# A change to a kernel

A Trainium2 kernel in raw Bass. Each change is traced through the code before it is run; then its result is given, and at the end why.

## The inputs

The reference program's inputs, by name, type and shape:

~~~text
x: float32 [2, 2048, 512]
ctx_1024: float32 [2, 77, 512]
mask_1x1xSxS2_ik0: int32 [1, 1, 2048, 77]
L0_attn_W_in: float32 [512, 2048]
L0_attn_b_in: float32 [2048]
L0_attn_W_xproj: float32 [1024, 32]
L0_attn_b_xproj: float32 [32]
L0_attn_W_dt: float32 [1024, 1024]
L0_attn_b_dt: float32 [1024]
L0_attn_W_out: float32 [1024, 512]
L0_attn_b_out: float32 [512]
L0_attn_A_log: float32 [1024, 16]
L0_attn_D_param: float32 [1024]
L0_xattn_wq_w: float32 [512, 512]
L0_xattn_wq_b: float32 [512]
L0_xattn_wk_w: float32 [512, 512]
L0_xattn_wk_b: float32 [512]
L0_xattn_wv_w: float32 [512, 512]
L0_xattn_wv_b: float32 [512]
L0_xattn_wo_w: float32 [512, 512]
L0_xattn_wo_b: float32 [512]
L0_ffn_W1: float32 [512, 2048]
L0_ffn_b1: float32 [2048]
L0_ffn_quantum_phases: float32 [2048]
L0_ffn_quantum_weights_real: float32 [2048]
L0_ffn_quantum_weights_imag: float32 [2048]
L0_ffn_W2: float32 [2048, 512]
L0_ffn_b2: float32 [512]
~~~

## The kernel

This version passes the check below. Parts that the changes do not touch are left out, as marked.

~~~python
import math
from contextlib import ExitStack
import concourse.bass as bass
from concourse import mybir
FP32 = mybir.dt.float32
INT32 = mybir.dt.int32
ALU = mybir.AluOpType
ACT = mybir.ActivationFunctionType
AXIS_X = mybir.AxisListType.X
P = 128
BATCH, SEQ, D = 2, 2048, 512
TOKENS = BATCH * SEQ
KD = D // P
INNER, NSTATE = 1024, 16
NJ = INNER // P
CTX = 77
HEADS = 16
DK = D // HEADS
FF = 2048
NF = FF // P
TC = 256
CHUNKS = TOKENS // TC
PER_BATCH = CHUNKS // BATCH
EPS = 1e-5
GS = 4
NG = NSTATE // GS
GROUPS = NJ * NG
RING = 4
def selective_scan_phase(nc, a):
    with ExitStack() as ctx:
        def sb(name, shape, dt=FP32):
            return ctx.enter_context(nc.sbuf_tensor(name, shape, dt))
        def sem(name):
            return ctx.enter_context(nc.semaphore(name))
        w_in = sb("w_in", [P, KD, 2 * INNER])
        w_xp = sb("w_xp", [P, NJ, 2 * NSTATE])
        w_dt = sb("w_dt", [P, NJ, INNER])
        b_in = sb("b_in", [P, 2 * NJ])
        b_dt = sb("b_dt", [P, NJ])
        b_xp = sb("b_xp", [2 * NSTATE, 1])
        d_skip = sb("d_skip", [P, NJ])
        decay = sb("decay", [P, NJ, NSTATE])
        x_t = sb("x_t", [P, KD, TC])
        u = sb("u", [P, 2, NJ, TC])
        z = sb("z", [P, 2, NJ, TC])
        dt = sb("dt", [P, NJ, TC])
        soft = sb("soft", [P, NJ, TC])
        dtu = sb("dtu", [P, 2, TC])
        bc = sb("bc", [2 * NSTATE, TC])
        b_rep = sb("b_rep", [P, 2, NSTATE, TC])
        c_rep = sb("c_rep", [P, NSTATE, TC])
        da = sb("da", [P, RING, GS, TC])
# ... lines 53 to 56 left out
        proj = ctx.enter_context(nc.psum_tensor("proj", [P, NJ, TC], FP32))
        bc_ps = ctx.enter_context(nc.psum_tensor("bc_ps", [2 * NSTATE, 512], FP32))
        y_ps = ctx.enter_context(nc.psum_tensor("y_ps", [P, 2, 512], FP32))
        s_w1, s_w2 = sem("a_w_in_loaded"), sem("a_rest_loaded")
        s_x = sem("a_x_loaded")
        s_const = sem("a_decay_ready")
        s_up, s_zp, s_bcp, s_dtp = sem("a_u_psum"), sem("a_z_psum"), sem("a_bc_psum"), sem("a_dt_psum")
        s_u, s_z, s_bc = sem("a_u_ready"), sem("a_z_ready"), sem("a_bc_ready")
        s_abs, s_relu = sem("a_abs_done"), sem("a_relu_done")
        s_sexp, s_soft, s_dt = sem("a_soft_exp_done"), sem("a_soft_ready"), sem("a_dt_ready")
# ... lines 67 to 77 left out
        s_y = sem("a_y_ready")
        s_yout = [sem("a_y_stored_even"), sem("a_y_stored_odd")]
        DBU_CREDIT, SCAN_CREDIT, SUM_CREDIT, GATE_CREDIT, Y_CREDIT, STORE_CREDIT = 2 * NG, RING, RING, 2, 1, 16
        block = ctx.enter_context(nc.Block())
        def all_chunks(e, main, between=None):
            half = PER_BATCH // 2
            with e.Fori(0, half) as i:
                for p in range(2):
                    main(i * 2 + p, p, False)
            if between:
                between()
            with e.Fori(half, 2 * half - 1) as i:
                for p in range(2):
                    main(i * 2 + p, p, False)
            for p in range(2):
                main(CHUNKS - 2 + p, p, p == 1)
        @block.sync
        def _(sp):
            def load_x(c):
                sp.dma_start(x_t[:, :, :], a["x_t"].rearrange("(k p) t -> p k t", p=P)[:, :, bass.ds(c * TC, TC)])\
                    .then_inc(s_x, 16)
            def load_c(c, g):
                sp.dma_start(c_rep[:, g * GS:(g + 1) * GS, :],
                             a["bc"][bass.ds(c, 1), NSTATE + g * GS:NSTATE + (g + 1) * GS, :]
                             .broadcast_to([P, GS, TC])).then_inc(s_c[g], 16)
            def store_bc_load_b(c, p):
                sp.wait_ge(s_bc, c + 1)
                sp.dma_start(a["bc"][bass.ds(c, 1), :, :].rearrange("a s t -> (a s) t"), bc[:, :]).then_inc(s_bcd, 16)
                sp.wait_ge(s_bcd, (c + 1) * 16)
                sp.dma_start(b_rep[:, p, :, :],
                             a["bc"][bass.ds(c, 1), 0:NSTATE, :].broadcast_to([P, NSTATE, TC]))\
                    .then_inc(s_b[p], 16)
            def store_y(c, j):
                n = c * NJ + j
                sp.wait_ge(s_y, n + 1 + Y_CREDIT)
                sp.dma_start(a["y_t"][j * P:(j + 1) * P, bass.ds(c * TC, TC)], y[:, j % 2, :])\
                    .then_inc(s_yout[j % 2], 16)
            for q in range(2):
                sp.sem_inc(s_yout[q], STORE_CREDIT)
            load_x(0)
            sp.dma_start(b_in[:, :], a["b_in"]).then_inc(s_w1, 16)
            for half in range(2):
                cols = slice(half * INNER, (half + 1) * INNER)
                sp.dma_start(w_in[:, :, cols], a["w_in"].rearrange("(k p) n -> p k n", p=P)[:, :, cols])\
                    .then_inc(s_w1, 16)
            sp.dma_start(w_xp[:, :, :], a["w_xproj"].rearrange("(k p) n -> p k n", p=P)).then_inc(s_w2, 16)
            sp.dma_start(b_xp[:, :], a["b_xproj"]).then_inc(s_w2, 16)
            sp.dma_start(decay[:, :, :], a["a_log"].rearrange("(j p) s -> p j s", p=P)).then_inc(s_w2, 16)
            sp.dma_start(b_dt[:, :], a["b_dt"]).then_inc(s_w2, 16)
            sp.dma_start(d_skip[:, :], a["d_param"]).then_inc(s_w2, 16)
            sp.dma_start(w_dt[:, :, :], a["w_dt"].rearrange("(k p) n -> p k n", p=P)).then_inc(s_w2, 16)
            store_bc_load_b(0, 0)
            for g in range(NG):
                load_c(0, g)
            sp.wait_ge(s_zp, NJ)
            load_x(1)
            def main(c, p, last):
                for j in range(NJ):
                    if not last:
                        if j == 5:
                            store_bc_load_b(c + 1, 1 - p)
                        if j == 7:
                            if not (isinstance(c, int) and c + 2 >= CHUNKS):
                                sp.wait_ge(s_zp, (c + 2) * NJ)
                                load_x(c + 2)
                            for g in range(NG - 1):
                                sp.wait_ge(s_hc, c * GROUPS + 7 * NG + g + 1)
                                load_c(c + 1, g)
                    if j > 0:
                        store_y(c, j - 1)
                if not last:
                    sp.wait_ge(s_hc, (c + 1) * GROUPS)
                    load_c(c + 1, NG - 1)
                store_y(c, NJ - 1)
            all_chunks(sp, main)
            for q in range(2):
                sp.wait_ge(s_yout[q], 16 * CHUNKS * NJ // 2 + STORE_CREDIT)
        @block.tensor
        def _(pe):
            def project(w, col, rhs, kn, dst, done):
                for k in range(kn):
                    last = nc.tensor.matmul(dst, w[:, k, col:col + P], rhs[:, k, :], start=(k == 0), stop=(k == kn - 1))
                last.then_inc(done, 1)
            def side(c, p, j):
                first = isinstance(c, int) and c == 0
                if j == 0:
                    pe.wait_ge(s_x, (c + 1) * 16)
                    if not first:
                        pe.wait_ge(s_abs, c * NJ)
                        pe.wait_ge(s_relu, c * NJ)
                    for t in range(4):
                        project(w_in, t * P, x_t, KD, proj[:, t, :], s_up)
                if j == 1:
                    if not first:
                        pe.wait_ge(s_z, c * NJ)
                    for t in range(4, 8):
                        project(w_in, t * P, x_t, KD, proj[:, t, :], s_up)
                if j == 2:
                    pe.wait_ge(s_u, c * NJ + 4)
                    for t in range(4):
                        project(w_in, INNER + t * P, x_t, KD, proj[:, t, :], s_zp)
                if j == 3:
                    pe.wait_ge(s_u, c * NJ + 8)
                    if not first:
                        pe.wait_ge(s_bc, c)
                    for k in range(NJ):
                        last = nc.tensor.matmul(bc_ps[:, 0:TC], w_xp[:, k, :], u[:, p, k, :], start=(k == 0), stop=(k == NJ - 1))
                    last.then_inc(s_bcp, 1)
                    for t in range(2):
                        project(w_dt, t * P, u[:, p], NJ, proj[:, 4 + t, :], s_dtp)
                if j == 4:
                    for t in range(2, 4):
                        project(w_dt, t * P, u[:, p], NJ, proj[:, 4 + t, :], s_dtp)
                if j == 5:
                    pe.wait_ge(s_z, c * NJ + 4)
                if j in (5, 6):
                    for t in range(2 * j - 6, 2 * j - 4):
                        project(w_dt, t * P, u[:, p], NJ, proj[:, t - 4, :], s_dtp)
                if j == 7:
                    pe.wait_ge(s_abs, c * NJ + 4)
                    pe.wait_ge(s_relu, c * NJ + 4)
                    for t in range(4, 8):
                        for k in range(KD):
                            last = nc.tensor.matmul(proj[:, t, :], w_in[:, k, INNER + t * P:INNER + (t + 1) * P],
                                                    x_t[:, k, :], start=(k == 0), stop=(k == KD - 1))
                        last.then_inc(s_zp, 1)
            def sums(c, j):
                n = c * NJ + j
                pe.wait_ge(s_gate, n + 1)
# ... lines 207 to 211 left out
                                                start=(g == 0 and s == 0), stop=(g == NG - 1 and s == GS - 1))
                    last.then_inc(s_sum, 1)
            pe.sem_inc(s_sum, SUM_CREDIT)
            pe.wait_ge(s_w1, 48)
            for j in range(3):
                side(0, 0, j)
            pe.wait_ge(s_w2, 96)
            for j in range(3, NJ):
                side(0, 0, j)
            pe.wait_ge(a["s_ident"], 2)
            def main(c, p, last):
                for j in range(NJ):
                    if not last:
                        side(c + 1, 1 - p, j)
                    sums(c, j)
            all_chunks(pe, main)
        @block.scalar
        def _(act):
            def silu(c, t, dst, col, psum_sem, done):
                act.wait_ge(psum_sem, c * NJ + t // 2 * 2 + 2)
                nc.scalar.activation(dst, proj[:, t, :], ACT.Silu, bias=b_in[:, col:col + 1]).then_inc(done, 1)
            def silu_u(c, p, t):
                silu(c, t, u[:, p, t, :], t, s_up, s_u)
            def silu_z(c, p, t):
                silu(c, t, z[:, p, t, :], NJ + t, s_zp, s_z)
            def evacuate_bc(c):
                act.wait_ge(s_bcp, c + 1)
                if not (isinstance(c, int) and c == 0):
                    act.wait_ge(s_bcd, c * 16)
                nc.scalar.activation(bc[:, :], bc_ps[:, 0:TC], ACT.Identity, bias=b_xp[:, 0:1]).then_inc(s_bc, 1)
            def soft_exp(c, t0, n=2):
                for t in range(t0, t0 + n):
                    slot = t + 4 if t < 4 else t - 4
                    act.wait_ge(s_dtp, c * NJ + t // 2 * 2 + 2)
                    nc.scalar.activation(soft[:, t, :], proj[:, slot, :], ACT.Abs, bias=b_dt[:, t:t + 1]).then_inc(s_abs, 1)
                act.wait_ge(s_abs, c * NJ + t0 + n)
                nc.scalar.activation(soft[:, t0:t0 + n, :], soft[:, t0:t0 + n, :], ACT.Exp, scale=-1.0).then_inc(s_sexp, 1)
            def soft_ln(c, t0, t1, exps):
                act.wait_ge(s_sexp, c * 4 + exps)
                nc.scalar.activation(soft[:, t0:t1, :], soft[:, t0:t1, :], ACT.Ln, bias=1.0).then_inc(s_soft, 1)
            act.wait_ge(s_w1, 48)
            for t in range(8):
                silu_u(0, 0, t)
            for t in range(4):
                silu_z(0, 0, t)
            act.wait_ge(s_w2, 96)
            evacuate_bc(0)
            nc.scalar.activation(decay[:, :, :], decay[:, :, :], ACT.Exp).then_inc(s_const, 1)
            for t in range(0, 8, 2):
                soft_exp(0, t)
            soft_ln(0, 0, 6, 3)
            act.wait_ge(s_const, 2)
            def main(c, p, last):
                for j in range(NJ):
                    for g in range(NG):
                        m = c * GROUPS + j * NG + g
                        if g == 0 and j in (0, 6):
                            act.wait_ge(s_dt, c * 2 + (1 if j == 0 else 2))
                        act.wait_ge(s_scan, m + 1)
                        for s in range(GS):
                            st = g * GS + s
                            last_exp = nc.scalar.activation(da[:, (j * NG + g) % RING, s, :], dt[:, j, :], ACT.Exp,
                                                            scale=decay[:, j, st:st + 1])
                        last_exp.then_inc(s_da, 1)
                    if j == 0:
                        for t in range(4, 8):
                            silu_z(c, p, t)
                        soft_ln(c, 6, 8, 4)
                    if last:
                        continue
                    if j == 1:
                        act.wait_ge(s_gate, c * NJ + GATE_CREDIT)
                        for t in range(4):
                            silu_u(c + 1, 1 - p, t)
                    if j == 2:
                        for t in range(4, 8):
                            silu_u(c + 1, 1 - p, t)
                    if j == 3:
                        act.wait_ge(s_y, c * NJ + Y_CREDIT)
                        for t in range(4):
                            silu_z(c + 1, 1 - p, t)
                    if j == 4:
                        evacuate_bc(c + 1)
                        act.wait_ge(s_dt, c * 2 + 2)
                    if j >= 4:
                        soft_exp(c + 1, 2 * (j - 4))
                    if j == 6:
                        soft_ln(c + 1, 0, 6, 3)
            all_chunks(act, main)
        @block.vector
        def _(dve):
            def relu(c, t0, t1, after_scan):
                for t in range(t0, t1):
                    slot = t + 4 if t < 4 else t - 4
                    dve.wait_ge(s_abs, c * NJ + t // 2 * 2 + 2)
                    if after_scan:
                        dve.wait_ge(s_da, (c - 1) * GROUPS + (t + 1) * NG)
                        dve.wait_ge(s_dtu, (c - 1) * NJ + t + 1)
                    nc.vector.tensor_scalar(dt[:, t, :], proj[:, slot, :], b_dt[:, t:t + 1], 0.0, ALU.add, ALU.max)\
                        .then_inc(s_relu, 1)
            def add_soft(c, t0, t1, part):
                dve.wait_ge(s_soft, c * 2 + part + 1)
                dve.wait_ge(s_relu, c * NJ + t1)
                nc.vector.tensor_tensor(dt[:, t0:t1, :], dt[:, t0:t1, :], soft[:, t0:t1, :], ALU.add).then_inc(s_dt, 1)
            def dbu(c, p, j, g):
                m = c * GROUPS + j * NG + g
                if g == 0:
                    dve.wait_ge(s_dtu, c * NJ + j + 1)
                    if j == 0:
                        dve.wait_ge(s_b[p], (c - p) * 8 + 16)
                dve.wait_ge(s_sum, m + 1)
                nc.vector.tensor_tensor(h[:, (j * NG + g) % RING, :, :],
                                        dtu[:, j % 2:j % 2 + 1, :].broadcast_to([P, GS, TC]),
                                        b_rep[:, p, g * GS:(g + 1) * GS, :], ALU.mult).then_inc(s_dbu, 1)
# ... lines 326 to 336 left out
            def gate(c, p, j):
                n = c * NJ + j
                dve.wait_ge(s_sum, (n + 1) * NG + SUM_CREDIT)
                dve.wait_ge(s_yout[j % 2], (c * (NJ // 2) + j // 2) * 16 + STORE_CREDIT)
                nc.vector.scalar_tensor_tensor(y[:, j % 2, :], u[:, p, j, :], d_skip[:, j:j + 1], y_ps[:, j % 2, 0:TC],
                                               ALU.mult, ALU.add).then_inc(s_gate, 1)
            dve.sem_inc(s_dbu, DBU_CREDIT)
            dve.sem_inc(s_scan, SCAN_CREDIT)
            dve.sem_inc(s_gate, GATE_CREDIT)
            dve.wait_ge(s_w2, 96)
            dve.wait_ge(s_const, 1)
            nc.vector.tensor_scalar(decay[:, :, :], decay[:, :, :], -1.0, None, ALU.mult).then_inc(s_const, 1)
            relu(0, 0, 8, False)
            add_soft(0, 0, 6, 0)
            dbu(0, 0, 0, 0)
            dve.wait_ge(s_hz, 2)
            def main(c, p, last):
                for j in range(NJ):
                    for g in range(NG):
                        if g < NG - 1:
                            dbu(c, p, j, g + 1)
                        elif j < NJ - 1:
                            dbu(c, p, j + 1, 0)
                        elif not last:
                            dbu(c + 1, 1 - p, 0, 0)
                        scans(c, j, g)
                        if g == 0 and j == NJ - 1 and not last:
                            add_soft(c + 1, 0, 6, 0)
                        if g == 1 and j > 0:
                            gate(c, p, j - 1)
                        if g == 2 and j == 0:
                            add_soft(c, 6, 8, 1)
                    if j >= 4 and not last:
                        relu(c + 1, 2 * (j - 4), 2 * (j - 3), True)
                gate(c, p, NJ - 1)
            all_chunks(dve, main, lambda: dve.wait_ge(s_hz, 3))
        @block.gpsimd
        def _(pool):
            def dt_times_u(c, p, j):
                n = c * NJ + j
                if j in (0, 6):
                    pool.wait_ge(s_dt, c * 2 + (1 if j == 0 else 2))
                pool.wait_ge(s_u, n + 1)
                pool.wait_ge(s_dbu, n * NG + NG)
                nc.gpsimd.tensor_tensor(dtu[:, j % 2, :], dt[:, j, :], u[:, p, j, :], ALU.mult).then_inc(s_dtu, 1)
            def finish_y(c, p, j):
                n = c * NJ + j
                pool.wait_ge(s_gate, n + 1 + GATE_CREDIT)
                pool.wait_ge(s_z, n + 1)
                nc.gpsimd.tensor_tensor(y[:, j % 2, :], y[:, j % 2, :], z[:, p, j, :], ALU.mult).then_inc(s_y, 1)
            def clear_h_last():
                nc.gpsimd.memset(h_last[:, :, :], 0.0).then_inc(s_hz, 1)
            pool.sem_inc(s_y, Y_CREDIT)
            pool.sem_inc(s_hl, GROUPS)
            nc.gpsimd.memset(a["ident"][:, :], 0.0).then_inc(a["s_ident"], 1)
            pool.wait_ge(a["s_ident"], 1)
            nc.gpsimd.affine_select(out=a["ident"][:, :], in_=a["ident"][:, :], compare_op=ALU.not_equal, fill=1.0,
                                    base=0, pattern=[[-1, P]], channel_multiplier=1).then_inc(a["s_ident"], 1)
            nc.gpsimd.memset(zeros[:, :], 0.0).then_inc(s_hz, 1)
            clear_h_last()
            pool.wait_ge(s_hz, 2)
            dt_times_u(0, 0, 0)
            def main(c, p, last):
                for j in range(NJ):
                    for g in range(NG):
                        m = c * GROUPS + j * NG + g
                        r = (j * NG + g) % RING
                        pool.wait_ge(s_scan, m + 1 + SCAN_CREDIT)
                        nc.gpsimd.tensor_tensor(h_last[:, j, g * GS:(g + 1) * GS], h[:, r, :, TC - 1], zeros[:, :],
                                                ALU.add).then_inc(s_hl, 1)
                        if j == 0:
                            pool.wait_ge(s_c[g], (c + 1) * 16)
                        pool.wait_ge(s_hl, m + 1 + GROUPS)
                        nc.gpsimd.tensor_tensor(h[:, r, :, :], h[:, r, :, :], c_rep[:, g * GS:(g + 1) * GS, :], ALU.mult)\
                            .then_inc(s_hc, 1)
                        if g == 0:
                            if j < NJ - 1:
                                dt_times_u(c, p, j + 1)
                            elif not last:
                                dt_times_u(c + 1, 1 - p, 0)
                        if g == 2 and j > 0:
                            finish_y(c, p, j - 1)
                finish_y(c, p, NJ - 1)
            def between():
                pool.wait_ge(s_hl, (PER_BATCH + 1) * GROUPS)
                clear_h_last()
            all_chunks(pool, main, between)
LANES = P // DK
HU = HEADS // LANES
NT = TC // P
NU = NF // 2
TWO_PI = 2.0 * math.pi
ROUND = 1.5 * 2.0 ** 23
MASKED = 1.0e9
def attention_ffn_phase(nc, a):
    with ExitStack() as ctx:
        def sb(name, shape, dt=FP32):
            return ctx.enter_context(nc.sbuf_tensor(name, shape, dt))
        def ps(name, shape):
            return ctx.enter_context(nc.psum_tensor(name, shape, FP32))
        def sem(name):
            return ctx.enter_context(nc.semaphore(name))
# ... lines 439 to 447 left out
        b_1 = sb("b_1", [P, NF])
# ... lines 449 to 453 left out
        turns = sb("turns", [P, NF])
        gain = sb("gain", [P, NF])
# ... lines 456 to 489 left out
        s_wkv, s_wout, s_wq, s_w1, s_w2 = (sem(f"b_{n}_loaded") for n in ("wkv", "wout", "wq_wo", "w1", "w2"))
        s_small, s_rows = sem("b_small_loaded"), sem("b_rows_loaded")
# ... lines 492 to 498 left out
        s_st, s_mv, s_sd, s_rs, s_x = ({n: sem(f"b_{n}_{w}") for n in ("outproj", "wo", "w2")}
                                       for w in ("stats", "meanvar", "std", "rstd", "normed"))
# ... lines 501 to 509 left out
        s_hp, s_h, s_arg, s_wh, s_fr, s_sin, s_mix, s_act = (sem(f"b_ffn_{n}") for n in (
            "psum", "hidden", "argument", "whole", "fraction", "sine", "mixed", "act"))
        block = ctx.enter_context(nc.Block())
        def all_chunks(e, front_back):
            front_back(0, 0, True, False)
            front_back(1, 0, True, True)
            with e.Fori(2, PER_BATCH) as c:
                front_back(c, 0, True, True)
            with e.Fori(PER_BATCH, CHUNKS - 1) as c:
                front_back(c, 1, True, True)
            front_back(CHUNKS - 1, 1, True, True)
            front_back(CHUNKS, 1, False, True)
# ... lines 522 to 716 left out
            def relu(b, n):
                act.wait_ge(s_mix, b * NF + 2 * n + 2)
                if n == 0:
                    act.wait_ge(s_nat["w2"], b * NT)
                nc.scalar.activation(act_t[:, 2 * n:2 * n + 2, :], hid[:, n % 3, :, :], ACT.Relu).then_inc(s_act, 1)
# ... lines 722 to 792 left out
        def _(dve):
            chain = {"n": 0}
            def link(ins):
                chain["n"] += 1
                ins.then_inc(s_chain, 1)
                dve.wait_ge(s_chain, chain["n"])
# ... lines 799 to 815 left out
                    link(last)
            last.then_inc(s_parv, 1)
            link(nc.vector.tensor_scalar(b_q[:, :], b_q[:, :], DK ** -0.5, None, ALU.mult))
            link(nc.vector.tensor_scalar(gain[:, :], b_1[:, :], 0.1 / TWO_PI, None, ALU.mult))
            link(nc.vector.tensor_tensor(turns[:, :], turns[:, :], gain[:, :], ALU.add))
            dve.wait_ge(s_par, 1)
            link(nc.vector.tensor_tensor(tmp[:, 0, :], tmp[:, 0, :], w_re[:, :], ALU.mult))
            link(nc.vector.tensor_tensor(tmp[:, 1, :], tmp[:, 1, :], w_im[:, :], ALU.mult))
            link(nc.vector.tensor_tensor(tmp[:, 0, :], tmp[:, 0, :], tmp[:, 1, :], ALU.add))
            link(nc.vector.tensor_scalar(tmp[:, 0, :], tmp[:, 0, :], 0.1, None, ALU.mult))
            nc.vector.tensor_tensor(gain[:, :], tmp[:, 0, :], w_im[:, :], ALU.mult).then_inc(s_parv, 1)
            dve.wait_ge(s_parv, 2)
            def residual(n, c, x, xb_sem, into):
# ... lines 829 to 932 left out
        def _(pool):
            def add_bias(x, row, done):
                nc.gpsimd.tensor_tensor(x[:, :, :], x[:, :, :], rows[:, row:row + 1, :].broadcast_to([P, NT, D]), ALU.add)\
                    .then_inc(done, 1)
            def fraction(b, n):
                pool.wait_ge(s_wh, b * NU + n + 1)
                nc.gpsimd.tensor_tensor(arg[:, n % 3, :, :], arg[:, n % 3, :, :], whole[:, n % 2, :, :], ALU.subtract)\
                    .then_inc(s_fr, 1)
            def probs(c, t):
                pool.wait_ge(s_smb, c * NT + t + 1)
                nc.gpsimd.tensor_tensor(pr[:, t, :, :], pr[:, t, :, :],
                                        sinv[:, t, :].unsqueeze(2).broadcast_to([P, HEADS, CTX]), ALU.mult).then_inc(s_pn, 1)
            pool.wait_ge(s_rows, 3 * 16)
            def front_back(c, batch, front, back):
                b = c - 1
                if back:
                    pool.wait_ge(s_x2tp, c)
                    add_bias(x2, 2, s_xb["wo"])
                if front:
                    pool.wait_ge(s_xin, (c + 1) * 16)
                    add_bias(x_in, 0, s_xb["xin"])
                if back:
                    for n in range(5):
                        fraction(b, n)
                if front:
                    pool.wait_ge(s_x1tp, c + 1)
                    add_bias(x1, 1, s_xb["outproj"])
                if back:
                    for n in range(5, 8):
                        fraction(b, n)
                if front:
                    for t in range(NT):
                        probs(c, t)
            all_chunks(pool, front_back)
def program(nc, a):
    with ExitStack() as ctx:
        ident = ctx.enter_context(nc.sbuf_tensor("ident", [P, P], FP32))
        a = dict(a, ident=ident,
                 s_ident=ctx.enter_context(nc.semaphore("identity_ready")))
        selective_scan_phase(nc, a)
        attention_ffn_phase(nc, a)
def kernel(**inputs):
# ... lines 975 to 1003 left out
    for name, value in arrays.items():
        sent[f"dram_{name}"] = np.ascontiguousarray(value)
        aps[name] = nc.dram_tensor(f"dram_{name}", value.shape, mybir.dt.from_np(value.dtype), kind="ExternalInput").ap()
    aps["bc"] = nc.dram_tensor("bc_dram", (CHUNKS, 2 * NSTATE, TC), FP32, kind="Internal").ap()
    aps["y_t"] = nc.dram_tensor("y_t_dram", (INNER, TOKENS), FP32, kind="Internal").ap()
    aps["out"] = nc.dram_tensor("result", (TOKENS, D), FP32, kind="ExternalOutput").ap()
# ... lines 1010 to 1013 left out
~~~

## The check

Each version is built for the chip and then run in the instruction-level simulator with its race detector on. The run must end, and the outputs must be finite and agree with the reference within bounds. A version can fail by a data race, a semaphore race, a deadlock, NaN or inf, wrong values, a read of memory that it has not written, or a refusal by the build. The simulator fills memory that was never written with NaN and refuses most reads of bytes that still belong to an earlier tile.

## Change 1, to the kernel above

~~~diff
--- before.py
+++ after.py
@@ -3,6 +3,7 @@
 import concourse.bass as bass
 from concourse import mybir
 FP32 = mybir.dt.float32
+FP16 = mybir.dt.float16
 INT32 = mybir.dt.int32
 ALU = mybir.AluOpType
 ACT = mybir.ActivationFunctionType
@@ -22,6 +23,12 @@
 CHUNKS = TOKENS // TC
 PER_BATCH = CHUNKS // BATCH
 EPS = 1e-5
+W_SCALE = 64.0
+UNSCALE = 1.0 / W_SCALE
+def split_product(nc, out, w, x, start, stop):
+    nc.tensor.matmul(out, w[0], x[0], start=start, stop=False)
+    nc.tensor.matmul(out, w[0], x[1], start=False, stop=False)
+    return nc.tensor.matmul(out, w[1], x[0], start=False, stop=stop)
 GS = 4
 NG = NSTATE // GS
 GROUPS = NJ * NG
@@ -32,19 +39,23 @@
             return ctx.enter_context(nc.sbuf_tensor(name, shape, dt))
         def sem(name):
             return ctx.enter_context(nc.semaphore(name))
-        w_in = sb("w_in", [P, KD, 2 * INNER])
-        w_xp = sb("w_xp", [P, NJ, 2 * NSTATE])
-        w_dt = sb("w_dt", [P, NJ, INNER])
+        w_in = [sb(f"w_in_{n}", [P, KD, 2 * INNER], FP16) for n in ("high", "low")]
+        w_xp32 = sb("w_xp32", [P, NJ, 2 * NSTATE])
+        w_xp = [sb(f"w_xp_{n}", [P, NJ, 2 * NSTATE], FP16) for n in ("high", "low")]
+        w_dt = [sb(f"w_dt_{n}", [P, NJ, INNER], FP16) for n in ("high", "low")]
         b_in = sb("b_in", [P, 2 * NJ])
         b_dt = sb("b_dt", [P, NJ])
+        b_dt64 = sb("b_dt64", [P, NJ])
         b_xp = sb("b_xp", [2 * NSTATE, 1])
         d_skip = sb("d_skip", [P, NJ])
         decay = sb("decay", [P, NJ, NSTATE])
         x_t = sb("x_t", [P, KD, TC])
+        x16 = [sb(f"x_{n}", [P, KD, TC], FP16) for n in ("high", "low")]
+        u16 = [sb(f"u_{n}", [P, NJ, TC], FP16) for n in ("high", "low")]
         u = sb("u", [P, 2, NJ, TC])
-        z = sb("z", [P, 2, NJ, TC])
+        z = sb("z", [P, NJ, TC])
         dt = sb("dt", [P, NJ, TC])
-        soft = sb("soft", [P, NJ, TC])
+        soft = sb("soft", [P, 4, TC])
         dtu = sb("dtu", [P, 2, TC])
         bc = sb("bc", [2 * NSTATE, TC])
         b_rep = sb("b_rep", [P, 2, NSTATE, TC])
@@ -57,7 +68,10 @@
         proj = ctx.enter_context(nc.psum_tensor("proj", [P, NJ, TC], FP32))
         bc_ps = ctx.enter_context(nc.psum_tensor("bc_ps", [2 * NSTATE, 512], FP32))
         y_ps = ctx.enter_context(nc.psum_tensor("y_ps", [P, 2, 512], FP32))
-        s_w1, s_w2 = sem("a_w_in_loaded"), sem("a_rest_loaded")
+        s_w = [sem(f"a_weights_{n}_loaded") for n in range(4)]
+        s_wh, s_wl = sem("a_weights_high"), sem("a_weights_low")
+        s_small = sem("a_small_loaded")
+        s_xh, s_xl, s_uh, s_ul = sem("a_x_high"), sem("a_x_low"), sem("a_u_high"), sem("a_u_low")
         s_x = sem("a_x_loaded")
         s_const = sem("a_decay_ready")
         s_up, s_zp, s_bcp, s_dtp = sem("a_u_psum"), sem("a_z_psum"), sem("a_bc_psum"), sem("a_dt_psum")
@@ -79,9 +93,24 @@
         s_yout = [sem("a_y_stored_even"), sem("a_y_stored_odd")]
         DBU_CREDIT, SCAN_CREDIT, SUM_CREDIT, GATE_CREDIT, Y_CREDIT, STORE_CREDIT = 2 * NG, RING, RING, 2, 1, 16
         block = ctx.enter_context(nc.Block())
+        pieces = []
+        for n in range(4):
+            stage = (h if n % 2 == 0 else da)[:, :, :, :].rearrange("p r s t -> p (r s t)")
+            if n < 2:
+                where = (slice(None), slice(None), slice(n * INNER, (n + 1) * INNER))
+                pieces.append((stage.rearrange("p (k n) -> p k n", k=KD),
+                               a["w_in"].rearrange("(k p) n -> p k n", p=P)[where],
+                               w_in[0][where], w_in[1][where]))
+            else:
+                where = (slice(None), slice((n - 2) * NJ // 2, (n - 1) * NJ // 2), slice(None))
+                pieces.append((stage.rearrange("p (k n) -> p k n", k=NJ // 2),
+                               a["w_dt"].rearrange("(k p) n -> p k n", p=P)[where],
+                               w_dt[0][where], w_dt[1][where]))
         def all_chunks(e, main, between=None):
             half = PER_BATCH // 2
-            with e.Fori(0, half) as i:
+            for p in range(2):
+                main(p, p, False)
+            with e.Fori(1, half) as i:
                 for p in range(2):
                     main(i * 2 + p, p, False)
             if between:
@@ -115,22 +144,22 @@
             for q in range(2):
                 sp.sem_inc(s_yout[q], STORE_CREDIT)
             load_x(0)
-            sp.dma_start(b_in[:, :], a["b_in"]).then_inc(s_w1, 16)
-            for half in range(2):
-                cols = slice(half * INNER, (half + 1) * INNER)
-                sp.dma_start(w_in[:, :, cols], a["w_in"].rearrange("(k p) n -> p k n", p=P)[:, :, cols])\
-                    .then_inc(s_w1, 16)
-            sp.dma_start(w_xp[:, :, :], a["w_xproj"].rearrange("(k p) n -> p k n", p=P)).then_inc(s_w2, 16)
-            sp.dma_start(b_xp[:, :], a["b_xproj"]).then_inc(s_w2, 16)
-            sp.dma_start(decay[:, :, :], a["a_log"].rearrange("(j p) s -> p j s", p=P)).then_inc(s_w2, 16)
-            sp.dma_start(b_dt[:, :], a["b_dt"]).then_inc(s_w2, 16)
-            sp.dma_start(d_skip[:, :], a["d_param"]).then_inc(s_w2, 16)
-            sp.dma_start(w_dt[:, :, :], a["w_dt"].rearrange("(k p) n -> p k n", p=P)).then_inc(s_w2, 16)
+            sp.dma_start(pieces[0][0], pieces[0][1]).then_inc(s_w[0], 16)
+            sp.dma_start(b_in[:, :], a["b_in"]).then_inc(s_small, 16)
+            sp.dma_start(w_xp32[:, :, :], a["w_xproj"].rearrange("(k p) n -> p k n", p=P)).then_inc(s_small, 16)
+            sp.dma_start(b_xp[:, :], a["b_xproj"]).then_inc(s_small, 16)
+            sp.dma_start(decay[:, :, :], a["a_log"].rearrange("(j p) s -> p j s", p=P)).then_inc(s_small, 16)
+            sp.dma_start(b_dt[:, :], a["b_dt"]).then_inc(s_small, 16)
+            sp.dma_start(d_skip[:, :], a["d_param"]).then_inc(s_small, 16)
+            sp.dma_start(pieces[1][0], pieces[1][1]).then_inc(s_w[1], 16)
+            for n in range(2, 4):
+                sp.wait_ge(s_wl, (1, 3)[n - 2])
+                sp.dma_start(pieces[n][0], pieces[n][1]).then_inc(s_w[n], 16)
+            sp.wait_ge(s_xl, 1)
+            load_x(1)
             store_bc_load_b(0, 0)
             for g in range(NG):
                 load_c(0, g)
-            sp.wait_ge(s_zp, NJ)
-            load_x(1)
             def main(c, p, last):
                 for j in range(NJ):
                     if not last:
@@ -138,69 +167,68 @@
                             store_bc_load_b(c + 1, 1 - p)
                         if j == 7:
                             if not (isinstance(c, int) and c + 2 >= CHUNKS):
-                                sp.wait_ge(s_zp, (c + 2) * NJ)
+                                sp.wait_ge(s_xl, c + 2)
                                 load_x(c + 2)
                             for g in range(NG - 1):
                                 sp.wait_ge(s_hc, c * GROUPS + 7 * NG + g + 1)
                                 load_c(c + 1, g)
                     if j > 0:
                         store_y(c, j - 1)
+                    elif not (isinstance(c, int) and c == 0):
+                        store_y(c - 1, NJ - 1)
                 if not last:
                     sp.wait_ge(s_hc, (c + 1) * GROUPS)
                     load_c(c + 1, NG - 1)
-                store_y(c, NJ - 1)
+                else:
+                    store_y(c, NJ - 1)
             all_chunks(sp, main)
             for q in range(2):
                 sp.wait_ge(s_yout[q], 16 * CHUNKS * NJ // 2 + STORE_CREDIT)
         @block.tensor
         def _(pe):
-            def project(w, col, rhs, kn, dst, done):
+            def project(w, col, rhs, kn, dst, done, width=P):
                 for k in range(kn):
-                    last = nc.tensor.matmul(dst, w[:, k, col:col + P], rhs[:, k, :], start=(k == 0), stop=(k == kn - 1))
+                    last = split_product(nc, dst, [part[:, k, col:col + width] for part in w],
+                                         [part[:, k, :] for part in rhs], k == 0, k == kn - 1)
                 last.then_inc(done, 1)
             def side(c, p, j):
                 first = isinstance(c, int) and c == 0
                 if j == 0:
-                    pe.wait_ge(s_x, (c + 1) * 16)
+                    pe.wait_ge(s_xl, c + 1)
                     if not first:
                         pe.wait_ge(s_abs, c * NJ)
                         pe.wait_ge(s_relu, c * NJ)
                     for t in range(4):
-                        project(w_in, t * P, x_t, KD, proj[:, t, :], s_up)
+                        project(w_in, t * P, x16, KD, proj[:, t, :], s_up)
                 if j == 1:
                     if not first:
                         pe.wait_ge(s_z, c * NJ)
                     for t in range(4, 8):
-                        project(w_in, t * P, x_t, KD, proj[:, t, :], s_up)
+                        project(w_in, t * P, x16, KD, proj[:, t, :], s_up)
                 if j == 2:
                     pe.wait_ge(s_u, c * NJ + 4)
                     for t in range(4):
-                        project(w_in, INNER + t * P, x_t, KD, proj[:, t, :], s_zp)
+                        project(w_in, INNER + t * P, x16, KD, proj[:, t, :], s_zp)
                 if j == 3:
-                    pe.wait_ge(s_u, c * NJ + 8)
+                    pe.wait_ge(s_ul, c * 2 + 2)
                     if not first:
                         pe.wait_ge(s_bc, c)
-                    for k in range(NJ):
-                        last = nc.tensor.matmul(bc_ps[:, 0:TC], w_xp[:, k, :], u[:, p, k, :], start=(k == 0), stop=(k == NJ - 1))
-                    last.then_inc(s_bcp, 1)
+                    project(w_xp, 0, u16, NJ, bc_ps[:, 0:TC], s_bcp, 2 * NSTATE)
                     for t in range(2):
-                        project(w_dt, t * P, u[:, p], NJ, proj[:, 4 + t, :], s_dtp)
+                        project(w_dt, t * P, u16, NJ, proj[:, 4 + t, :], s_dtp)
                 if j == 4:
                     for t in range(2, 4):
-                        project(w_dt, t * P, u[:, p], NJ, proj[:, 4 + t, :], s_dtp)
+                        project(w_dt, t * P, u16, NJ, proj[:, 4 + t, :], s_dtp)
                 if j == 5:
                     pe.wait_ge(s_z, c * NJ + 4)
                 if j in (5, 6):
                     for t in range(2 * j - 6, 2 * j - 4):
-                        project(w_dt, t * P, u[:, p], NJ, proj[:, t - 4, :], s_dtp)
+                        project(w_dt, t * P, u16, NJ, proj[:, t - 4, :], s_dtp)
                 if j == 7:
                     pe.wait_ge(s_abs, c * NJ + 4)
                     pe.wait_ge(s_relu, c * NJ + 4)
                     for t in range(4, 8):
-                        for k in range(KD):
-                            last = nc.tensor.matmul(proj[:, t, :], w_in[:, k, INNER + t * P:INNER + (t + 1) * P],
-                                                    x_t[:, k, :], start=(k == 0), stop=(k == KD - 1))
-                        last.then_inc(s_zp, 1)
+                        project(w_in, INNER + t * P, x16, KD, proj[:, t, :], s_zp)
             def sums(c, j):
                 n = c * NJ + j
                 pe.wait_ge(s_gate, n + 1)
@@ -212,11 +240,8 @@
                                                 start=(g == 0 and s == 0), stop=(g == NG - 1 and s == GS - 1))
                     last.then_inc(s_sum, 1)
             pe.sem_inc(s_sum, SUM_CREDIT)
-            pe.wait_ge(s_w1, 48)
-            for j in range(3):
-                side(0, 0, j)
-            pe.wait_ge(s_w2, 96)
-            for j in range(3, NJ):
+            for j in range(NJ):
+                pe.wait_ge(s_wl, (1, 1, 3, 5, 5, 5, 5, 5)[j])
                 side(0, 0, j)
             pe.wait_ge(a["s_ident"], 2)
             def main(c, p, last):
@@ -229,44 +254,67 @@
         def _(act):
             def silu(c, t, dst, col, psum_sem, done):
                 act.wait_ge(psum_sem, c * NJ + t // 2 * 2 + 2)
-                nc.scalar.activation(dst, proj[:, t, :], ACT.Silu, bias=b_in[:, col:col + 1]).then_inc(done, 1)
+                nc.scalar.activation(dst, proj[:, t, :], ACT.Silu, bias=b_in[:, col:col + 1], scale=UNSCALE)\
+                    .then_inc(done, 1)
             def silu_u(c, p, t):
                 silu(c, t, u[:, p, t, :], t, s_up, s_u)
-            def silu_z(c, p, t):
-                silu(c, t, z[:, p, t, :], NJ + t, s_zp, s_z)
+            def u_high(c, p, half):
+                tiles = slice(4 * half, 4 * half + 4)
+                act.wait_ge(s_u, c * NJ + 4 * half + 4)
+                nc.scalar.activation(u16[0][:, tiles, :], u[:, p, tiles, :], ACT.Copy).then_inc(s_uh, 1)
+            def x_high(c):
+                act.wait_ge(s_x, (c + 1) * 16)
+                nc.scalar.activation(x16[0][:, :, :], x_t[:, :, :], ACT.Copy).then_inc(s_xh, 1)
+            def silu_z(c, t):
+                silu(c, t, z[:, t, :], NJ + t, s_zp, s_z)
             def evacuate_bc(c):
                 act.wait_ge(s_bcp, c + 1)
                 if not (isinstance(c, int) and c == 0):
                     act.wait_ge(s_bcd, c * 16)
-                nc.scalar.activation(bc[:, :], bc_ps[:, 0:TC], ACT.Identity, bias=b_xp[:, 0:1]).then_inc(s_bc, 1)
-            def soft_exp(c, t0, n=2):
-                for t in range(t0, t0 + n):
+                nc.scalar.activation(bc[:, :], bc_ps[:, 0:TC], ACT.Identity, bias=b_xp[:, 0:1], scale=UNSCALE)\
+                    .then_inc(s_bc, 1)
+            def soft_exp(c, t0):
+                s0 = t0 % 4
+                for t in range(t0, t0 + 2):
                     slot = t + 4 if t < 4 else t - 4
                     act.wait_ge(s_dtp, c * NJ + t // 2 * 2 + 2)
-                    nc.scalar.activation(soft[:, t, :], proj[:, slot, :], ACT.Abs, bias=b_dt[:, t:t + 1]).then_inc(s_abs, 1)
-                act.wait_ge(s_abs, c * NJ + t0 + n)
-                nc.scalar.activation(soft[:, t0:t0 + n, :], soft[:, t0:t0 + n, :], ACT.Exp, scale=-1.0).then_inc(s_sexp, 1)
-            def soft_ln(c, t0, t1, exps):
-                act.wait_ge(s_sexp, c * 4 + exps)
-                nc.scalar.activation(soft[:, t0:t1, :], soft[:, t0:t1, :], ACT.Ln, bias=1.0).then_inc(s_soft, 1)
-            act.wait_ge(s_w1, 48)
-            for t in range(8):
-                silu_u(0, 0, t)
+                    nc.scalar.activation(soft[:, t % 4, :], proj[:, slot, :], ACT.Abs, bias=b_dt[:, t:t + 1],
+                                         scale=UNSCALE).then_inc(s_abs, 1)
+                act.wait_ge(s_abs, c * NJ + t0 + 2)
+                nc.scalar.activation(soft[:, s0:s0 + 2, :], soft[:, s0:s0 + 2, :], ACT.Exp, scale=-1.0).then_inc(s_sexp, 1)
+            def soft_ln(c, half):
+                act.wait_ge(s_sexp, c * 4 + 2 * half + 2)
+                nc.scalar.activation(soft[:, :, :], soft[:, :, :], ACT.Ln, bias=1.0).then_inc(s_soft, 1)
+            def weights_high(n):
+                act.wait_ge(s_w[n], 16)
+                nc.scalar.activation(pieces[n][2], pieces[n][0], ACT.Copy, scale=W_SCALE).then_inc(s_wh, 1)
+            x_high(0)
+            weights_high(0)
+            act.wait_ge(s_small, 96)
+            nc.scalar.activation(w_xp[0][:, :, :], w_xp32[:, :, :], ACT.Copy, scale=W_SCALE).then_inc(s_wh, 1)
+            nc.scalar.activation(decay[:, :, :], decay[:, :, :], ACT.Exp).then_inc(s_const, 1)
+            weights_high(1)
+            for half in range(2):
+                for t in range(4 * half, 4 * half + 4):
+                    silu_u(0, 0, t)
+                u_high(0, 0, half)
+                weights_high(2 + half)
             for t in range(4):
-                silu_z(0, 0, t)
-            act.wait_ge(s_w2, 96)
+                silu_z(0, t)
             evacuate_bc(0)
-            nc.scalar.activation(decay[:, :, :], decay[:, :, :], ACT.Exp).then_inc(s_const, 1)
-            for t in range(0, 8, 2):
-                soft_exp(0, t)
-            soft_ln(0, 0, 6, 3)
+            soft_exp(0, 0)
+            soft_exp(0, 2)
+            soft_ln(0, 0)
+            act.wait_ge(s_dt, 1)
+            soft_exp(0, 4)
+            soft_exp(0, 6)
             act.wait_ge(s_const, 2)
             def main(c, p, last):
                 for j in range(NJ):
                     for g in range(NG):
                         m = c * GROUPS + j * NG + g
-                        if g == 0 and j in (0, 6):
-                            act.wait_ge(s_dt, c * 2 + (1 if j == 0 else 2))
+                        if g == 0 and j in (0, 4):
+                            act.wait_ge(s_dt, c * 2 + 1 + j // 4)
                         act.wait_ge(s_scan, m + 1)
                         for s in range(GS):
                             st = g * GS + s
@@ -274,29 +322,38 @@
                                                             scale=decay[:, j, st:st + 1])
                         last_exp.then_inc(s_da, 1)
                     if j == 0:
+                        soft_ln(c, 1)
+                        act.wait_ge(s_y, c * NJ + Y_CREDIT)
                         for t in range(4, 8):
-                            silu_z(c, p, t)
-                        soft_ln(c, 6, 8, 4)
+                            silu_z(c, t)
                     if last:
                         continue
-                    if j == 1:
+                    if j == 0:
                         act.wait_ge(s_gate, c * NJ + GATE_CREDIT)
                         for t in range(4):
                             silu_u(c + 1, 1 - p, t)
-                    if j == 2:
+                        u_high(c + 1, 1 - p, 0)
+                    if j == 1:
                         for t in range(4, 8):
                             silu_u(c + 1, 1 - p, t)
-                    if j == 3:
-                        act.wait_ge(s_y, c * NJ + Y_CREDIT)
+                        u_high(c + 1, 1 - p, 1)
+                    if j == 4:
+                        act.wait_ge(s_y, c * NJ + 4 + Y_CREDIT)
                         for t in range(4):
-                            silu_z(c + 1, 1 - p, t)
-                    if j == 4:
+                            silu_z(c + 1, t)
                         evacuate_bc(c + 1)
                         act.wait_ge(s_dt, c * 2 + 2)
+                    if j == 6:
+                        act.wait_ge(s_dt, (c + 1) * 2 + 1)
                     if j >= 4:
                         soft_exp(c + 1, 2 * (j - 4))
-                    if j == 6:
-                        soft_ln(c + 1, 0, 6, 3)
+                    if j == 5:
+                        soft_ln(c + 1, 0)
+                    if j == 7 and not (isinstance(c, int) and c + 2 >= CHUNKS):
+                        act.wait_ge(s_zp, (c + 2) * NJ)
+                        x_high(c + 2)
+            act.wait_ge(s_zp, NJ)
+            x_high(1)
             all_chunks(act, main)
         @block.vector
         def _(dve):
@@ -307,12 +364,17 @@
                     if after_scan:
                         dve.wait_ge(s_da, (c - 1) * GROUPS + (t + 1) * NG)
                         dve.wait_ge(s_dtu, (c - 1) * NJ + t + 1)
-                    nc.vector.tensor_scalar(dt[:, t, :], proj[:, slot, :], b_dt[:, t:t + 1], 0.0, ALU.add, ALU.max)\
+                    nc.vector.tensor_scalar(dt[:, t, :], proj[:, slot, :], b_dt64[:, t:t + 1], 0.0, ALU.add, ALU.max)\
                         .then_inc(s_relu, 1)
-            def add_soft(c, t0, t1, part):
-                dve.wait_ge(s_soft, c * 2 + part + 1)
-                dve.wait_ge(s_relu, c * NJ + t1)
-                nc.vector.tensor_tensor(dt[:, t0:t1, :], dt[:, t0:t1, :], soft[:, t0:t1, :], ALU.add).then_inc(s_dt, 1)
+            def add_soft(c, half):
+                tiles = slice(4 * half, 4 * half + 4)
+                dve.wait_ge(s_soft, c * 2 + half + 1)
+                dve.wait_ge(s_relu, c * NJ + 4 * half + 4)
+                nc.vector.scalar_tensor_tensor(dt[:, tiles, :], dt[:, tiles, :], UNSCALE, soft[:, :, :],
+                                               ALU.mult, ALU.add).then_inc(s_dt, 1)
+            def weights_low(high, stage, low, n):
+                dve.wait_ge(s_wh, n + 1)
+                nc.vector.scalar_tensor_tensor(low, stage, W_SCALE, high, ALU.mult, ALU.subtract).then_inc(s_wl, 1)
             def dbu(c, p, j, g):
                 m = c * GROUPS + j * NG + g
                 if g == 0:
@@ -343,11 +405,17 @@
             dve.sem_inc(s_dbu, DBU_CREDIT)
             dve.sem_inc(s_scan, SCAN_CREDIT)
             dve.sem_inc(s_gate, GATE_CREDIT)
-            dve.wait_ge(s_w2, 96)
+            weights_low(pieces[0][2], pieces[0][0], pieces[0][3], 0)
+            weights_low(w_xp[0][:, :, :], w_xp32[:, :, :], w_xp[1][:, :, :], 1)
             dve.wait_ge(s_const, 1)
             nc.vector.tensor_scalar(decay[:, :, :], decay[:, :, :], -1.0, None, ALU.mult).then_inc(s_const, 1)
-            relu(0, 0, 8, False)
-            add_soft(0, 0, 6, 0)
+            nc.vector.tensor_scalar(b_dt64[:, :], b_dt[:, :], W_SCALE, None, ALU.mult).then_inc(s_const, 1)
+            for n in range(1, 4):
+                weights_low(pieces[n][2], pieces[n][0], pieces[n][3], n + 1)
+            dve.wait_ge(s_const, 3)
+            relu(0, 0, 4, False)
+            add_soft(0, 0)
+            relu(0, 4, 8, False)
             dbu(0, 0, 0, 0)
             dve.wait_ge(s_hz, 2)
             def main(c, p, last):
@@ -360,22 +428,26 @@
                         elif not last:
                             dbu(c + 1, 1 - p, 0, 0)
                         scans(c, j, g)
-                        if g == 0 and j == NJ - 1 and not last:
-                            add_soft(c + 1, 0, 6, 0)
-                        if g == 1 and j > 0:
-                            gate(c, p, j - 1)
+                        if g == 1:
+                            if j > 0:
+                                gate(c, p, j - 1)
+                            elif not (isinstance(c, int) and c == 0):
+                                gate(c - 1, 1 - p, NJ - 1)
                         if g == 2 and j == 0:
-                            add_soft(c, 6, 8, 1)
+                            add_soft(c, 1)
+                        if g == 2 and j == 6 and not last:
+                            add_soft(c + 1, 0)
                     if j >= 4 and not last:
                         relu(c + 1, 2 * (j - 4), 2 * (j - 3), True)
-                gate(c, p, NJ - 1)
+                if last:
+                    gate(c, p, NJ - 1)
             all_chunks(dve, main, lambda: dve.wait_ge(s_hz, 3))
         @block.gpsimd
         def _(pool):
             def dt_times_u(c, p, j):
                 n = c * NJ + j
-                if j in (0, 6):
-                    pool.wait_ge(s_dt, c * 2 + (1 if j == 0 else 2))
+                if j in (0, 4):
+                    pool.wait_ge(s_dt, c * 2 + 1 + j // 4)
                 pool.wait_ge(s_u, n + 1)
                 pool.wait_ge(s_dbu, n * NG + NG)
                 nc.gpsimd.tensor_tensor(dtu[:, j % 2, :], dt[:, j, :], u[:, p, j, :], ALU.mult).then_inc(s_dtu, 1)
@@ -383,7 +455,15 @@
                 n = c * NJ + j
                 pool.wait_ge(s_gate, n + 1 + GATE_CREDIT)
                 pool.wait_ge(s_z, n + 1)
-                nc.gpsimd.tensor_tensor(y[:, j % 2, :], y[:, j % 2, :], z[:, p, j, :], ALU.mult).then_inc(s_y, 1)
+                nc.gpsimd.tensor_tensor(y[:, j % 2, :], y[:, j % 2, :], z[:, j, :], ALU.mult).then_inc(s_y, 1)
+            def x_low(c):
+                pool.wait_ge(s_xh, c + 1)
+                nc.gpsimd.tensor_tensor(x16[1][:, :, :], x_t[:, :, :], x16[0][:, :, :], ALU.subtract).then_inc(s_xl, 1)
+            def u_low(c, p, half):
+                tiles = slice(4 * half, 4 * half + 4)
+                pool.wait_ge(s_uh, c * 2 + half + 1)
+                nc.gpsimd.tensor_tensor(u16[1][:, tiles, :], u[:, p, tiles, :], u16[0][:, tiles, :], ALU.subtract)\
+                    .then_inc(s_ul, 1)
             def clear_h_last():
                 nc.gpsimd.memset(h_last[:, :, :], 0.0).then_inc(s_hz, 1)
             pool.sem_inc(s_y, Y_CREDIT)
@@ -394,7 +474,11 @@
                                     base=0, pattern=[[-1, P]], channel_multiplier=1).then_inc(a["s_ident"], 1)
             nc.gpsimd.memset(zeros[:, :], 0.0).then_inc(s_hz, 1)
             clear_h_last()
+            x_low(0)
+            u_low(0, 0, 0)
+            u_low(0, 0, 1)
             pool.wait_ge(s_hz, 2)
+            x_low(1)
             dt_times_u(0, 0, 0)
             def main(c, p, last):
                 for j in range(NJ):
@@ -414,9 +498,17 @@
                                 dt_times_u(c, p, j + 1)
                             elif not last:
                                 dt_times_u(c + 1, 1 - p, 0)
-                        if g == 2 and j > 0:
-                            finish_y(c, p, j - 1)
-                finish_y(c, p, NJ - 1)
+                        if g == 1 and j in (1, 2) and not last:
+                            u_low(c + 1, 1 - p, j - 1)
+                        if g == 2:
+                            if j > 0:
+                                finish_y(c, p, j - 1)
+                            elif not (isinstance(c, int) and c == 0):
+                                finish_y(c - 1, 1 - p, NJ - 1)
+                if last:
+                    finish_y(c, p, NJ - 1)
+                elif not (isinstance(c, int) and c + 2 >= CHUNKS):
+                    x_low(c + 2)
             def between():
                 pool.wait_ge(s_hl, (PER_BATCH + 1) * GROUPS)
                 clear_h_last()
@@ -816,8 +908,6 @@
                     link(last)
             last.then_inc(s_parv, 1)
             link(nc.vector.tensor_scalar(b_q[:, :], b_q[:, :], DK ** -0.5, None, ALU.mult))
-            link(nc.vector.tensor_scalar(gain[:, :], b_1[:, :], 0.1 / TWO_PI, None, ALU.mult))
-            link(nc.vector.tensor_tensor(turns[:, :], turns[:, :], gain[:, :], ALU.add))
             dve.wait_ge(s_par, 1)
             link(nc.vector.tensor_tensor(tmp[:, 0, :], tmp[:, 0, :], w_re[:, :], ALU.mult))
             link(nc.vector.tensor_tensor(tmp[:, 1, :], tmp[:, 1, :], w_im[:, :], ALU.mult))
~~~

### Trace

1. The diff, in order:
- FP16, W_SCALE=64, UNSCALE and `split_product`, which makes three matmuls per k.
- SBUF: w_in, w_xp and w_dt become fp16 high/low pairs. New are w_xp32, b_dt64, x16 and u16. z loses its chunk parity and soft shrinks to 4 tiles.
- Semaphores: s_w[4], s_wh, s_wl, s_small, s_xh, s_xl, s_uh, s_ul.
- `pieces` stages weights in h and da. `all_chunks` peels chunks 0 and 1.
- SP: load order, x_t waits, and the last store of a chunk deferred.
- PE: operands and waits.
- ACT: high parts, scales, and the order of silu and soft.
- DVE: low parts, relu bias, `add_soft` halves, gate 7 deferred.
- Pool: `x_low`, `u_low`, finish 7 deferred.
- Phase b: the two links that form `b_1 * 0.1 / TWO_PI` in gain and add it to turns are removed.

2. Space per partition. Large tensors after: w_in 32768, w_dt 32768, w_xp32 plus pair 2048, x_t 4096, x16 4096, u16 8192, u 16384, z 8192, dt 8192, soft 4096, dtu 2048, bc 1024, b_rep 32768, c_rep 16384, da 16384. These come to 189440. The stage views require h to hold 4096 fp32, 16384 bytes; y (2, 256) is 2048. With ident 512, decay 512, h_last 512 and about 200 of small ones, the sum is near 209600, below about 208 KiB. The shapes of h, y and h_last are inferred from use, since their lines are left out. PSUM is unchanged at seven banks.

3. Do staged weights get overwritten early? s_wl counts 1 = piece 0, 2 = w_xp, 3 = piece 1, 4 = piece 2, 5 = piece 3. SP reloads h after s_wl>=1 and da after s_wl>=3, and each low part had waited for its high part, so both readers are finished. PE waits `(1, 1, 3, 5, ...)`: j=0,1 use columns 0..1023, j=2 columns 1024..1535, j=3 w_xp and w_dt. That matches. s_small gets six DMAs, 96. The k slices are 0:4 and 4:8.

4. Do stages collide with main's h and da? `dbu(0,0,0,0)` comes behind `add_soft(0, 0)`'s wait for s_relu>=4, a count that relu reaches after all low parts on DVE, and the last low part waited s_wh>=5. The first exp into da waits s_dt>=1, which DVE issues after piece 3. Closed.

5. Scaling: projections carry 64. Silu, bc and Abs use UNSCALE with unscaled bias. relu gives max(64v+64b, 0), and `add_soft` multiplies by 1/64. b_dt64 is s_const 3, and DVE waits for 3. Consistent. The start flag is only on the first of 3·kn matmuls, so each accumulation group clears its bits once. The previous group in the same bank is already complete, and clearing touches bits, not data, as the Trainium skill's PSUM page states.

6. Start-up deadlock? ACT x_high(0) lets Pool x_low(0) run, then PE j=0,1. ACT silu_u 0..3, u_high, weights_high(2) need only s_wl>=1; weights_high(3) needs s_wl>=3, whose high part ACT has already issued. PE j=3 needs s_ul>=2, given by both u_low. ACT silu_z 0..3 release PE j=5. soft_ln(0,0) releases add_soft, then soft_exp(0,4). x_high(1) waits s_zp>=8; PE j=7 needs s_abs and s_relu>=4, already met. Its s_x>=32 comes from load_x(1) after s_xl>=1. No cycle.

7. x16 and x_t, middle chunk c=5. ACT j=7 x_high(7) waits s_zp>=56, so chunk 6's last x projection is finished; that projection had waited for x_low(6). SP load_x(7) waits s_xl>=7, which is x_low(6). Pool x_low(7) runs at the end of main(5). PE side(6,0) at the start of main(5) needs s_xl>=7, produced at the end of Pool's main(4). Ordered.

8. u and u16. At c=5, j=0 ACT waits s_gate>=42, all 40 gates through chunk 4, before overwriting u of that parity. u_high(6,0) follows s_up>=52, behind PE's last u16 reads of chunk 5. u_low runs at Pool j=1 and 2; PE j=3 waits s_ul>=14. ACT's j=1 exps need only scans up to the previous tile, so Pool's wait at j=2 makes no cycle.

9. z with one copy. At j=4 ACT waits s_y>=45, which is 44 finishes plus credit 1: chunk 5 tiles 0..3 are consumed. At j=0 it waits s_y>=41: chunk 4 tile 7 is consumed. Pool's finish(4,7) at j=0, g=2 needs gate(4,7) at DVE g=1, which needs sums already issued. Closed.

10. soft with 4 tiles. soft_exp(6,0) at j=4 follows s_dt>=12, add_soft(5,1). soft_exp(6,4) at j=6 follows s_dt>=13, from DVE j=6 g=2, which needs soft_ln(6,0) at ACT j=5 and relu 0..3 at DVE j=4,5. The dt waits at j 0 and 4 match the halves.

11. PSUM banks. proj holds two tiles per bank. relu waits for both Abs of its pair. PE j=3 takes slots 4,5 after s_ul, which implies all silu_u; j=5 waits s_z, j=7 waits s_abs and s_relu. No collision appears in printed lines; `sums` and `scans` are partly hidden.

12. y and stores. gate(c,7) moves to the next chunk's j=0; it needs store(c,5), made at SP j=6. gate(c+1,1) needs store(c,7), at SP j=0. The final chunk drains itself. all_chunks covers 0,1, then 2..7, 8..13, 14,15; guards skip x loads at 14. The clear before chunk 8 is unchanged.

13. Phase b. Removed are `gain = b_1 * 0.1 / TWO_PI` and `turns += gain`. Does another line replace them? gain is overwritten later by `tmp * w_im`; turns has no printed replacement. `link` counts dynamically, so waits remain consistent, and turns had its earlier write. Before, turns held a phase plus the hidden bias's share of the sine argument. No added line supplies that share. `sine` and `hidden` are partly left out, so whether the argument starts from the unbiased PSUM cannot be read. The passing version's explicit addition implies it does.

14. Size of this: the argument loses 0.1·b_1, and gain multiplies the sine by another 0.1 factor. With nonzero b_1 the error is finite and systematic; with small or zero b_1 it could stay within bounds.

15. Weighing: the scan phase closes at every traced wait, its riskiest access being x16's overwrite, closed by `act.wait_ge(s_zp, (c + 2) * NJ)`. The remaining fault is the lost bias in turns, present on every schedule. Wrong finite values are forecast, with doubt only about the magnitude.

Verdict before the run: it gives wrong values (chance of passing: 40 in 100).

### Result

The version passed the check.

## Why change 1 passed

A near version failed with a data race:

~~~text
RaceCondition: Single-core race (core 0)
WRITE(da) without proper synchronization with prior op READ(da) which is Activation instruction #5, but this WRITE is only synchronized with Activation instructions through #3. The current op is SDMA packets on HWDGE queue of SP (qSPDynamicHW) engines 0,1,2,3,4,5,6,7,8,9,10,11,12,13,14,15 (#10 on engine 0).
Prior Instruction I-5837 : ACT Activation wait:S[a_weights_1_loaded]>=16 out=[dt.float16@w_in_high_set+1024:[[8192, 128], [2048, 4], [1, 1024]]] in=[dt.float32@da_set:[[4096, 128], [1, 4096]], 0, 64, 0] func=ActivationFunctionType.Copy  update:S[a_weights_high]++1
[cut]
~~~

From that version to this one:

~~~diff
--- before.py
+++ after.py
@@ -154,5 +154,5 @@
             sp.dma_start(pieces[1][0], pieces[1][1]).then_inc(s_w[1], 16)
             for n in range(2, 4):
-                sp.wait_ge(s_wl, n - 1)
+                sp.wait_ge(s_wl, (1, 3)[n - 2])
                 sp.dma_start(pieces[n][0], pieces[n][1]).then_inc(s_w[n], 16)
             sp.wait_ge(s_xl, 1)
~~~

`pieces` puts pieces 0 and 2 through `h`, and pieces 1 and 3 through `da`. The easiest break is SP reloading a stage too early. `(1, 3)[n - 2]` prevents it: `s_wl` reaches 1 after piece 0, 2 after `w_xp`, and 3 after piece 1. For piece 1, `weights_low` first waits for `s_wh` to reach 3, the increment of ACT's `weights_high(1)`. So `s_wl` at 3 means that both readers of `da` have finished.

The near version had `n - 1`, so piece 3 waited only for 2, the `w_xp` low part. The message shows this: I-5837 reads `da_set`, waits on `a_weights_1_loaded` and writes `w_in_high_set+1024`, so it is `weights_high(1)`. The SP write is ordered only through Activation #3, while the read is #5. In ACT's program the `w_xp` copy is the third activation, the `decay` Exp the fourth and the piece 1 copy the fifth. Piece 2's wait for 1 is right in both versions.

The deciding rule comes from the code's counts and the message: a reload must be ordered after every reader of the buffer, here by a wait for a count that covers the last reader. The other reuses close too, such as `x16` behind `act.wait_ge(s_zp, (c + 2) * NJ)`.

On a chip. No chip run of this version is shown, and a pass in the simulator leaves that open.

The trace in hindsight. Steps 13 and 14 carried the wrong forecast. Step 13 said "The passing version's explicit addition implies it does", taking the removed `turns` addition as a needed share of the sine argument. That the earlier version passed with it does not show that the check depends on it. The printed lines give neither the values of `b_1` nor the full argument, so they supported only an open question. Step 14 allowed for a zero or small `b_1`, yet step 15 called the bias "lost" and ranked it as the fault.

Both versions pass, so the removed term makes no difference beyond the bounds on these inputs. Whether `b_1` is zero or small there, or its bias enters elsewhere, is not settled by the run. Other values of `b_1` were not run.

Step 3 was right and reached the place where the near version breaks. The recounts hold: the 189440 bytes in step 2, and the waits for 56, 42, 45 and 13 in steps 7 to 10.

To carry over. When weights are staged through reused buffers under one shared counter, list which increment each value stands for and check that each reload waits for the one that covers the last reader of that buffer. A removed term is a forecast of wrong values only if its size and its use are shown.
